# Group norm, 1x1 convolution, gated two-branch spatial filters, fuse, residual add

A Trainium2 kernel in raw Bass, and a series of changes to it. Each change is traced through the code, then its result is given.

Each of 32 images is handled in seven groups of eight rows, and `x_ring` holds two images while the sync engine loads ahead and stores behind. The tensor engine convolves x with norm-scaled weights into `f_bank`, transposes the rectified result into `ft_bank`, applies the spatial taps as band matrices that accumulate in `odd_bank` and `even_bank`, and fuses the bands into three `y_bank` buffers. The scalar engine rounds the high halves of x, of the transposed tiles and of the band sums, gpsimd forms the low halves of x, and the vector engine forms the other low halves, adds results into `x_ring` and computes the next image's statistics. Counting semaphores order the engines, with waits computed from image and group numbers. `ft_hi` and `ft_lo` have two parities, and groups 6 and 0 of consecutive images both use parity 0.

## The inputs

The reference program's inputs, by name, type and shape:

~~~text
x: float32 [32, 512, 56, 56]
L0_conv_W_conv: float32 [128, 512]
L0_conv_b_conv: float32 [128]
L0_conv_wk: float32 [25]
L0_conv_bk: float32 [25]
L0_conv_wck: float32 []
L0_conv_bck: float32 []
L0_conv_wk2: float32 [9]
L0_conv_bk2: float32 [9]
L0_conv_wck2: float32 []
L0_conv_bck2: float32 []
L0_conv_W_fuse: float32 [256, 128]
L0_conv_b_fuse: float32 [256]
~~~

## The kernel

This version passes the check below.

~~~python
from contextlib import ExitStack
import concourse.bass as bass
from concourse import mybir
ALU = mybir.AluOpType
ACT = mybir.ActivationFunctionType
AX = mybir.AxisListType
F32 = mybir.dt.float32
F32R = mybir.dt.float32r
F16 = mybir.dt.float16
U32 = mybir.dt.uint32
P = 128
N, C, H, W = 32, 512, 56, 56
CM = 128
CT = C // P
CPG = 16
EPS = 1e-5
K1, K2 = 5, 3
HALO = 2
HW = H * W
GROUP_ROWS = 8
GROUPS = H // GROUP_ROWS
CHUNK = GROUP_ROWS * W
BAND_ROWS = GROUP_ROWS // 2
BAND = BAND_ROWS * W
TILE_ROWS, TILE_COLS = 4, 28
TILE = TILE_ROWS * TILE_COLS
ROW_BLOCKS = GROUP_ROWS // TILE_ROWS
COL_BLOCKS = W // TILE_COLS
TILES = ROW_BLOCKS * COL_BLOCKS
WIN_ROWS = TILE_ROWS + 2 * HALO
WIN_COLS = TILE_COLS + 2 * HALO
WIN = WIN_ROWS * WIN_COLS
RING = 2 * GROUPS
AHEAD = RING - 1
CHUNKS = N * GROUPS
Y_BANK = (0, 1, 2, 0)
Y_BANK_BAND = (1, 2)
Y_START = 1
BN = 6
Y_STEP = CT
Y_EDGE = CT // 2
Y_IMAGE = Y_STEP * (GROUPS - 1) + 2 * Y_EDGE
O_IMAGE = 2 * GROUPS
VAR_AT, PAIR_AT, GAIN_AT = 2 * CT, 16, P
NORM_STEPS = 10
ODD, EVEN, TAIL = range(3)
SPLIT = 2.0 ** 11
TOP = 2.0 ** 14
XN_MAX = (CPG * HW) ** 0.5
XN_MEAN_MAX = CPG ** 0.5
TINY = 2.0 ** -60
def window(q):
    left, right = TILE_COLS * q - HALO, TILE_COLS * (q + 1) + HALO
    lo, hi = max(left, 0), min(right, W)
    return lo, hi, lo - left, hi - left
def share(b, band_row):
    top = TILE_ROWS * b - HALO
    lo, hi = max(top, band_row), min(top + WIN_ROWS, band_row + BAND_ROWS)
    return lo - band_row, lo - top, hi - lo
def build(nc, x, w_conv, b_conv, wk, bk, wck, bck, wk2, bk2, wck2, bck2, w_fuse, b_fuse, out):
    x_chunks = x.rearrange("n (t p) h w -> n p t (h w)", p=P)
    out_chunks = out.rearrange("n (t p) h w -> n p t (h w)", p=P)
    with ExitStack() as ctx:
        def sb(name, shape, dt=F32):
            return ctx.enter_context(nc.sbuf_tensor(name, shape, dt))
        def bank(name):
            return ctx.enter_context(nc.psum_tensor(name, [P, 512], F32))
        def sem(name):
            return ctx.enter_context(nc.semaphore(name))
        x_ring = sb("x_ring", [P, CT, RING * CHUNK])
        x_hi = sb("x_hi", [P, CT, CHUNK], F32R)
        x_lo = sb("x_lo", [P, CT, CHUNK], F32R)
        f_row = sb("f_row", [P, COL_BLOCKS, ROW_BLOCKS * TILE])
        gft = sb("gft", [P, TILES * CM])
        gain_rows = sb("gain_rows", [P, CM])
        gain_diag = sb("gain_diag", [P, CM])
        scaled_shift = sb("scaled_shift", [P, WIN])
        ft_hi = sb("ft_hi", [P, 2, 2, TILES * CM], F16)
        ft_lo = sb("ft_lo", [P, 2, 2, TILES * CM], F16)
        o_hi = sb("o_hi", [P, 3, 2, BAND], F32R)
        o_lo = sb("o_lo", [P, 3, 2, BAND], F32R)
        band_hi = sb("band_hi", [P, 2, 2, WIN], F16)
        band_lo = sb("band_lo", [P, 2, 2, WIN], F16)
        band_hi_down = sb("band_hi_down", [P, 2, 2, WIN], F16)
        band_f32 = sb("band_f32", [P, 2, 2, WIN])
        shifts = sb("shifts", [P, WIN_ROWS + 2 * HALO, WIN_COLS + 2 * HALO])
        wconv_raw = sb("wconv_raw", [P, C])
        wfuse_raw = sb("wfuse_raw", [P, 2, CM])
        wconv_t = sb("wconv_t", [P, CT, CM])
        wn = sb("wn", [P, CT, CM])
        wn_hi = sb("wn_hi", [P, CT, CM], F32R)
        wn_lo = sb("wn_lo", [P, CT, CM], F32R)
        wfuse_t = sb("wfuse_t", [P, 2, P])
        wfuse_hi = sb("wfuse_hi", [P, 2, P], F32R)
        wfuse_lo = sb("wfuse_lo", [P, 2, P], F32R)
        ident = sb("ident", [P, P])
        group_avg = sb("group_avg", [P, P])
        ones = sb("ones", [P, P])
        T1, T2 = K1 * K1, K2 * K2
        KC = 2 * T1 + 2 * T2 + 4
        taps_row = sb("taps_row", [1, KC])
        taps = sb("taps", [P, KC])
        tap_coef = sb("tap_coef", [P, 2, T1 + T2])
        bconv = sb("bconv", [P, 1])
        bfuse = sb("bfuse", [P, 2])
        stats = sb("stats", [P, CT, GROUPS * BN])
        chan = sb("chan", [P, CT, 2])
        grp = sb("grp", [P, CT, 2])
        dev = sb("dev", [P, CT])
        dev2 = sb("dev2", [P, CT])
        var = sb("var", [P, CT])
        std = sb("std", [P, CT])
        rstd = sb("rstd", [P, CT])
        newton = sb("newton", [P, CT])
        rvec = sb("rvec", [P, CT])
        shift_pair = sb("shift_pair", [P, CT, 2])
        wsq = sb("wsq", [P, C])
        wnorm2 = sb("wnorm2", [P, C // CPG])
        wnorm = sb("wnorm", [P, C // CPG])
        wreach = sb("wreach", [P, 1])
        babs = sb("babs", [P, 1])
        bound = sb("bound", [P, 4])
        tap_abs = sb("tap_abs", [P, 2, T1 + T2])
        f_scale = sb("f_scale", [P, 1])
        tap_scale = sb("tap_scale", [P, 1])
        o_scale = sb("o_scale", [P, 1])
        bias_f = sb("bias_f", [P, 1])
        gain = sb("gain", [P, 1])
        odd_bank = bank("odd_bank")
        even_bank = bank("even_bank")
        f_bank = bank("f_bank")
        ft_bank = bank("ft_bank")
        y_bank = [bank("y_bank0"), bank("y_bank1"), bank("y_bank2")]
        small_bank = bank("small_bank")
        def band_view(b):
            return b[:, 0:2 * BAND].rearrange("p (k r w) -> p k r w", k=2, w=W)
        odd_v, even_v = band_view(odd_bank), band_view(even_bank)
        def band_columns(b):
            return b[:, 0:2 * BAND].rearrange("p (k n) -> p k n", k=2)
        first_loaded = [sem(f"first_loaded{k}") for k in range(GROUPS)]
        x_loaded = sem("x_loaded")
        y_stored = sem("y_stored")
        params_loaded = sem("params_loaded")
        masks_zeroed = sem("masks_zeroed")
        masks_ready = sem("masks_ready")
        setup_mm = sem("setup_mm")
        wconv_ready = sem("wconv_ready")
        wfuse_ready = sem("wfuse_ready")
        wnorm2_ready = sem("wnorm2_ready")
        wnorm_ready = sem("wnorm_ready")
        bands_ready = sem("bands_ready")
        dve_chain = sem("dve_chain")
        norm_step = sem("norm_step")
        stats_done = sem("stats_done")
        chan_ready = sem("chan_ready")
        grp_done = sem("grp_done")
        dev_ready = sem("dev_ready")
        var_ready = sem("var_ready")
        std_ready = sem("std_ready")
        pair_ready = sem("pair_ready")
        pair_done = sem("pair_done")
        wn_ready = sem("wn_ready")
        bias_ready = sem("bias_ready")
        gain_ready = sem("gain_ready")
        gain_done = sem("gain_done")
        gain_rows_ready = sem("gain_rows_ready")
        coef_ready = sem("coef_ready")
        bands2_step = sem("bands2_step")
        bands2_ready = sem("bands2_ready")
        xh_ready = sem("xh_ready")
        xl_ready = sem("xl_ready")
        f_done = sem("f_done")
        f_ready = sem("f_ready")
        t_done = sem("t_done")
        gft_ready = sem("gft_ready")
        fth_ready = sem("fth_ready")
        ftl_ready = sem("ftl_ready")
        odd_done = sem("odd_done")
        even_done = sem("even_done")
        oh_ready = sem("oh_ready")
        ol_ready = sem("ol_ready")
        y_done = sem("y_done")
        y_added = sem("y_added")
        block = ctx.enter_context(nc.Block())
        def slot(n):
            return (n % 2) * HW
        def group_no(n, j):
            return GROUPS * n + j
        def odd_split(n, j):
            return O_IMAGE * n + 2 * j + 2
        def even_split(n, j):
            return O_IMAGE * n + 2 * j + 1
        def y_no(n, j, t):
            return Y_IMAGE * n + Y_STEP * (j - 1) + Y_EDGE + t + 1
        def y_first(n, t):
            return Y_IMAGE * n + t + 1
        def loaded(n, j):
            return 16 * (group_no(n, j) - GROUPS + 1)
        @block.sync
        def _(sp):
            def load(n, j, signal):
                at = (GROUPS * n + j) * CHUNK
                sp.dma_start(x_ring[:, :, at:at + CHUNK],
                             x_chunks[n, :, :, j * CHUNK:(j + 1) * CHUNK]).then_inc(signal, 16)
            load(0, 0, first_loaded[0])
            sp.dma_start(wconv_raw[:, :], w_conv).then_inc(params_loaded, 16)
            sp.dma_start(wfuse_raw[:, :, :], w_fuse.rearrange("(h p) c -> p h c", p=P)).then_inc(params_loaded, 16)
            sp.dma_start(bconv[:, :], b_conv.rearrange("(p a) -> p a", a=1)).then_inc(params_loaded, 16)
            for h in range(2):
                sp.dma_start(bfuse[:, h:h + 1], b_fuse[h * P:(h + 1) * P].rearrange("(p a) -> p a", a=1))\
                    .then_inc(params_loaded, 16)
            at = 0
            for v, size in ((wk, T1), (bk, T1), (wk2, T2), (bk2, T2), (wck, 1), (bck, 1), (wck2, 1), (bck2, 1)):
                sp.dma_start(taps_row[:, at:at + size], v.rearrange("(a n) -> a n", a=1)).then_inc(params_loaded, 16)
                at += size
            for k in range(1, GROUPS):
                load(0, k, first_loaded[k])
            for k in range(GROUPS, AHEAD):
                load(1, k - GROUPS, x_loaded)
                sp.wait_ge(x_loaded, loaded(1, k - GROUPS))
            START = 16 * (AHEAD - GROUPS)
            sp.sem_inc(y_stored, START)
            def store(k, earlier=True):
                n, j = k // GROUPS, k % GROUPS
                if isinstance(k, int) and k == CHUNKS - 1:
                    sp.wait_ge(y_added, Y_START + Y_IMAGE * N)
                else:
                    sp.wait_ge(y_added, Y_START + y_no(n, j + 1, Y_STEP - 1))
                if earlier:
                    sp.wait_ge(y_stored, 16 * k + START)
                    sp.wait_ge(x_loaded, 16 * k + START if loads else START + 16 * (CHUNKS - AHEAD))
                sp.dma_start(out_chunks[n, :, :, bass.ds(j * CHUNK, CHUNK)],
                             x_ring[:, :, bass.ds((k % RING) * CHUNK, CHUNK)]).then_inc(y_stored, 16)
            def load_ahead(k):
                m = k + AHEAD
                sp.dma_start(x_ring[:, :, bass.ds((m % RING) * CHUNK, CHUNK)],
                             x_chunks[m // GROUPS, :, :, bass.ds(m % GROUPS * CHUNK, CHUNK)]).then_inc(x_loaded, 16)
            loads = True
            store(0, earlier=False)
            load_ahead(0)
            with sp.Fori(1, CHUNKS - AHEAD) as k:
                store(k)
                load_ahead(k)
            loads = False
            with sp.Fori(CHUNKS - AHEAD, CHUNKS - 1) as k:
                store(k)
            store(CHUNKS - 1)
            sp.wait_ge(y_stored, START + 16 * CHUNKS)
        @block.gpsimd
        def _(pool):
            pool.memset(ident[:, :], 0.0).then_inc(masks_zeroed, 1)
            pool.memset(shifts[:, :, :], 0.0).then_inc(masks_zeroed, 1)
            pool.memset(group_avg[:, :], 1.0 / CPG).then_inc(masks_zeroed, 1)
            pool.memset(ones[:, :], 1.0).then_inc(masks_ready, 1)
            pool.wait_ge(masks_zeroed, 3)
            pool.affine_select(out=ident[:, :], in_=ident[:, :], compare_op=ALU.not_equal, fill=1.0,
                               base=0, pattern=[[-1, P]], channel_multiplier=1).then_inc(masks_ready, 1)
            inner = shifts[0:TILE, 2 * HALO:2 * HALO + TILE_ROWS, 2 * HALO:2 * HALO + TILE_COLS]
            pool.affine_select(out=inner, in_=inner, compare_op=ALU.not_equal, fill=1.0, base=0,
                               pattern=[[TILE_COLS, TILE_ROWS], [1, TILE_COLS]],
                               channel_multiplier=-1).then_inc(masks_ready, 1)
            ga = group_avg[:, :].rearrange("p (g e) -> p g e", e=CPG)
            pool.affine_select(out=ga, in_=ga, compare_op=ALU.is_ge, fill=0.0, base=0,
                               pattern=[[-CPG, P // CPG], [0, CPG]], channel_multiplier=1).then_inc(masks_zeroed, 1)
            pool.wait_ge(masks_zeroed, 4)
            pool.affine_select(out=ga, in_=ga, compare_op=ALU.is_ge, fill=0.0, base=CPG - 1,
                               pattern=[[CPG, P // CPG], [0, CPG]], channel_multiplier=-1).then_inc(masks_ready, 1)
            def split_x(n, j, at):
                for t in range(CT):
                    pool.wait_ge(xh_ready, CT * group_no(n, j) + t + 1)
                    pool.tensor_tensor(x_lo[:, t, :], x_ring[:, t, bass.ds(at, CHUNK)],
                                       x_hi[:, t, :].bitcast(F32), ALU.subtract).then_inc(xl_ready, 1)
            def image(n, final):
                here, there = pool.snap(slot(n)), pool.snap(slot(n + 1))
                split_x(n, 2, here + 2 * CHUNK)
                with pool.Fori(0, 4) as jj:
                    split_x(n, jj + 3, here + (jj + 3) * CHUNK)
                if not final:
                    split_x(n + 1, 0, there)
                    split_x(n + 1, 1, there + CHUNK)
            split_x(0, 0, 0)
            pool.wait_ge(coef_ready, 1)
            steps = 0
            scaled = scaled_shift[0:TILE, :].rearrange("p (r c) -> p r c", c=WIN_COLS)
            for tap in range(T2):
                dr, dc = 2 * (tap // K2), 2 * (tap % K2)
                view = shifts[0:TILE, dr:dr + WIN_ROWS, dc:dc + WIN_COLS]
                for ab in range(2):
                    acc = band_f32[0:TILE, ab, 1, :].rearrange("p (r c) -> p r c", c=WIN_COLS)
                    coef = tap_coef[0:TILE, ab, T1 + tap:T1 + tap + 1]
                    pool.tensor_scalar(acc if tap == 0 else scaled, view, coef, None, ALU.mult)\
                        .then_inc(bands2_step, 1)
                    steps += 1
                    pool.wait_ge(bands2_step, steps)
                    if tap > 0:
                        ins = pool.tensor_tensor(acc, acc, scaled, ALU.add)
                        ins.then_inc(bands2_step, 1)
                        steps += 1
                        pool.wait_ge(bands2_step, steps)
            pool.memset(scaled_shift[:, 0:1], 0.0).then_inc(bands2_ready, 1)
            split_x(0, 1, CHUNK)
            with pool.Fori(0, N - 1) as n:
                image(n, False)
            image(N - 1, True)
        @block.scalar
        def _(act):
            def root(n):
                act.wait_ge(var_ready, n + 1)
                nc.scalar.activation(std[:, :], var[:, :], ACT.Sqrt).then_inc(std_ready, 1)
            def round_x(at, tiles):
                for t in tiles:
                    nc.scalar.activation(x_hi[:, t, :], x_ring[:, t, bass.ds(at, CHUNK)],
                                         ACT.Copy).then_inc(xh_ready, 1)
            def make_f(g):
                act.wait_ge(f_done, g + 1)
                by_rows = f_bank[:, 0:CHUNK].rearrange("p (r q c) -> p r q c", q=COL_BLOCKS, c=TILE_COLS)
                by_tiles = f_row[:, :, :].rearrange("p q (r c) -> p r q c", c=TILE_COLS)
                nc.scalar.activation(by_tiles, by_rows, ACT.Relu,
                                     bias=bias_f[:, 0:1], scale=f_scale[:, 0:1]).then_inc(f_ready, 1)
            def round_ft(g, parity):
                act.wait_ge(t_done, g + 1)
                nc.scalar.activation(ft_hi[0:TILE, parity, 0, :], ft_bank[0:TILE, :],
                                     ACT.Copy, scale=1.0 / SPLIT).then_inc(fth_ready, 1)
            def round_gft(g, parity):
                act.wait_ge(gft_ready, g + 1)
                nc.scalar.activation(ft_hi[0:TILE, parity, 1, :], gft[0:TILE, :],
                                     ACT.Copy, scale=1.0 / SPLIT).then_inc(fth_ready, 1)
            def round_band(b, to):
                nc.scalar.activation(o_hi[:, to, :, :], band_columns(b), ACT.Copy,
                                     scale=o_scale[:, 0:1]).then_inc(oh_ready, 1)
            def step(n, j, parity, here, there, first=False, last=False, norm=None, more=True):
                g = group_no(n, j)
                if not first:
                    act.wait_ge(odd_done, g)
                    round_band(odd_bank, ODD)
                act.wait_ge(even_done, g + 1)
                round_band(even_bank, EVEN)
                if not more:
                    act.wait_ge(odd_done, g + 1)
                    round_band(odd_bank, TAIL)
                    return
                if last:
                    act.wait_ge(bias_ready, n + 2)
                    ahead = there + CHUNK
                else:
                    ahead = there if norm else here + (j + 2) * CHUNK
                make_f(g + 1)
                if last or norm:
                    act.wait_ge(x_loaded, loaded(n + 1, 1 if last else 0))
                rounds = norm is not False
                if rounds:
                    round_x(ahead, (0,))
                round_ft(g + 1, parity)
                if norm:
                    root(n + 1)
                if last:
                    act.wait_ge(odd_done, g + 1)
                    round_band(odd_bank, TAIL)
                if rounds:
                    round_x(ahead, (1, 2))
                round_gft(g + 1, parity)
                if rounds:
                    round_x(ahead, (3,))
            def image(n, final):
                here, there = act.snap(slot(n)), act.snap(slot(n + 1))
                step(n, 0, 1, here, there, first=True)
                with act.Fori(0, 2) as jj:
                    step(n, 2 * jj + 1, 0, here, there)
                    step(n, 2 * jj + 2, 1, here, there)
                step(n, 5, 0, here, there, norm=not final)
                step(n, 6, 0, here, there, last=True, more=not final)
            act.wait_ge(wnorm2_ready, 1)
            nc.scalar.activation(wnorm[:, :], wnorm2[:, :], ACT.Sqrt).then_inc(wnorm_ready, 1)
            act.wait_ge(first_loaded[0], 16)
            round_x(0, range(CT))
            root(0)
            act.wait_ge(bias_ready, 1)
            make_f(0)
            act.wait_ge(first_loaded[1], 16)
            round_x(CHUNK, range(CT))
            round_ft(0, 0)
            round_gft(0, 0)
            with act.Fori(0, N - 1) as n:
                image(n, False)
            image(N - 1, True)
        @block.vector
        def _(dve):
            links = [0]
            def link(ins):
                links[0] += 1
                ins.then_inc(dve_chain, 1)
                dve.wait_ge(dve_chain, links[0])
            nc.vector.memset(newton[:, :], 0.0).then_inc(y_added, Y_START)
            dve.wait_ge(setup_mm, 1)
            link(nc.vector.tensor_copy(taps[:, :], small_bank[:, 0:KC]))
            s = 2 * T1 + 2 * T2
            for at, a0, b0, T, k in ((0, 0, T1, T1, s), (T1, 2 * T1, 2 * T1 + T2, T2, s + 2)):
                nc.vector.tensor_scalar(tap_coef[:, 1, at:at + T], taps[:, a0:a0 + T], taps[:, k:k + 1],
                                        None, ALU.mult)
                link(nc.vector.tensor_scalar(tap_coef[:, 0, at:at + T], taps[:, b0:b0 + T], taps[:, k:k + 1],
                                             taps[:, k + 1:k + 2], ALU.mult, ALU.add))
            link(nc.vector.tensor_tensor(wsq[:, :], wconv_raw[:, :], wconv_raw[:, :], ALU.mult))
            nc.vector.tensor_reduce(wnorm2[:, :], wsq[:, :].rearrange("p (g e) -> p g e", e=CPG),
                                    AX.X, ALU.add).then_inc(wnorm2_ready, 1)
            link(nc.vector.tensor_scalar(babs[:, :], bconv[:, :], -1.0, None, ALU.mult))
            link(nc.vector.tensor_tensor(babs[:, :], babs[:, :], bconv[:, :], ALU.max))
            dve.wait_ge(wnorm_ready, 1)
            link(nc.vector.tensor_reduce(wreach[:, :], wnorm[:, :], AX.X, ALU.add))
            link(nc.vector.tensor_scalar(bound[:, 0:1], wreach[:, :], XN_MEAN_MAX, babs[:, 0:1], ALU.mult, ALU.add))
            link(nc.vector.tensor_scalar(bound[:, 1:2], wreach[:, :], XN_MAX, babs[:, 0:1], ALU.mult, ALU.add))
            link(nc.vector.tensor_scalar(bound[:, 0:1], bound[:, 0:1], 1.0, None, ALU.max))
            link(nc.vector.tensor_scalar(bound[:, 2:3], bound[:, 1:2], bound[:, 0:1], TINY, ALU.mult, ALU.max))
            link(nc.vector.tensor_scalar(tap_abs[:, :, :], tap_coef[:, :, :], -1.0, None, ALU.mult))
            link(nc.vector.tensor_tensor(tap_abs[:, :, :], tap_abs[:, :, :], tap_coef[:, :, :], ALU.max))
            link(nc.vector.tensor_reduce(bound[:, 3:4], tap_abs[:, :, :].rearrange("p a t -> p (a t)"),
                                         AX.X, ALU.max))
            link(nc.vector.tensor_scalar(bound[:, 3:4], bound[:, 3:4], TINY, None, ALU.max))
            link(nc.vector.tensor_scalar(bound[:, 2:4].bitcast(U32), bound[:, 2:4].bitcast(U32), 0x7F800000,
                                         None, ALU.bitwise_and))
            link(nc.vector.reciprocal(bound[:, 0:2], bound[:, 2:4]))
            nc.vector.tensor_scalar(f_scale[:, :], bound[:, 0:1], TOP * SPLIT, None, ALU.mult)
            nc.vector.tensor_scalar(o_scale[:, :], bound[:, 2:3], 1.0 / TOP, bound[:, 3:4], ALU.mult, ALU.mult)
            link(nc.vector.tensor_scalar(tap_scale[:, :], bound[:, 1:2], TOP, None, ALU.mult))
            link(nc.vector.tensor_scalar(o_scale[:, :], o_scale[:, :], 1.0 / TOP, None, ALU.mult))
            nc.vector.tensor_scalar(tap_coef[:, :, :], tap_coef[:, :, :], tap_scale[:, 0:1], None,
                                    ALU.mult).then_inc(coef_ready, 1)
            dve.wait_ge(coef_ready, 1)
            dve.wait_ge(setup_mm, 2)
            nc.vector.tensor_copy(wconv_t[:, :, :],
                                  y_bank[0][:, :].rearrange("p (t o) -> p t o", t=CT)).then_inc(wconv_ready, 1)
            dve.wait_ge(setup_mm, 3)
            link(nc.vector.tensor_copy(wfuse_t[:, :, :], y_bank[1][:, 0:2 * P].rearrange("p (h o) -> p h o", h=2)))
            link(nc.vector.tensor_copy(wfuse_hi[:, :, :], wfuse_t[:, :, :]))
            nc.vector.tensor_tensor(wfuse_lo[:, :, :], wfuse_t[:, :, :], wfuse_hi[:, :, :].bitcast(F32),
                                    ALU.subtract).then_inc(wfuse_ready, 1)
            def channel_stats(at, k, tiles=range(CT)):
                for t in tiles:
                    ins = nc.vector.bn_stats(stats[:, t, bass.ds(BN * k, BN)], x_ring[:, t, bass.ds(at, CHUNK)])
                return ins
            def small(ins, n, k):
                ins.then_inc(norm_step, 1)
                dve.wait_ge(norm_step, NORM_STEPS * n + k)
            def norm_channels(n):
                dve.wait_ge(stats_done, 2 * n + 2)
                nc.vector.memset(newton[:, :], 0.0)
                for t in range(CT):
                    ins = nc.vector.bn_aggr(chan[:, t, :], stats[:, t, :])
                ins.then_inc(chan_ready, 1)
            def norm_deviations(n):
                dve.wait_ge(grp_done, 2 * n + 1)
                small(nc.vector.tensor_copy(grp[:, :, :], small_bank[:, 0:2 * CT].rearrange("p (t s) -> p t s", s=2)),
                      n, 1)
                small(nc.vector.tensor_tensor(dev[:, :], chan[:, :, 0], grp[:, :, 0], ALU.subtract), n, 2)
                nc.vector.tensor_tensor(dev2[:, :], dev[:, :], dev[:, :], ALU.mult).then_inc(dev_ready, 1)
            def norm_variance(n):
                dve.wait_ge(grp_done, 2 * n + 2)
                nc.vector.scalar_tensor_tensor(var[:, :], small_bank[:, VAR_AT:VAR_AT + CT], EPS, grp[:, :, 1],
                                               ALU.add, ALU.add).then_inc(var_ready, 1)
            def norm_factors(n):
                dve.wait_ge(std_ready, n + 1)
                small(nc.vector.reciprocal(rstd[:, :], std[:, :]), n, 3)
                small(nc.vector.tensor_tensor(newton[:, :], rstd[:, :], rstd[:, :], ALU.mult), n, 4)
                small(nc.vector.tensor_tensor(newton[:, :], newton[:, :], var[:, :], ALU.mult), n, 5)
                small(nc.vector.tensor_scalar(newton[:, :], newton[:, :], -0.5, 1.5, ALU.mult, ALU.add), n, 6)
                small(nc.vector.tensor_tensor(rvec[:, :], newton[:, :], rstd[:, :], ALU.mult), n, 7)
                nc.vector.scalar_tensor_tensor(shift_pair[:, :, 0], grp[:, :, 0], -1.0, rvec[:, :],
                                               ALU.mult, ALU.mult)
                nc.vector.tensor_tensor(shift_pair[:, :, 1], dev[:, :], rvec[:, :], ALU.mult).then_inc(pair_ready, 1)
            def norm_weights(n):
                for t in range(CT):
                    ins = nc.vector.tensor_scalar(wn[:, t, :], wconv_t[:, t, :], rvec[:, t:t + 1], None, ALU.mult)
                small(ins, n, 8)
                small(nc.vector.tensor_copy(wn_hi[:, :, :], wn[:, :, :]), n, 9)
                nc.vector.tensor_tensor(wn_lo[:, :, :], wn[:, :, :], wn_hi[:, :, :].bitcast(F32),
                                        ALU.subtract).then_inc(wn_ready, 1)
            def norm_biases(n):
                dve.wait_ge(pair_done, n + 1)
                nc.vector.tensor_scalar(bias_f[:, :], small_bank[:, PAIR_AT:PAIR_AT + 1], bconv[:, 0:1],
                                        f_scale[:, 0:1], ALU.add, ALU.mult).then_inc(bias_ready, 1)
                small(nc.vector.tensor_scalar(gain[:, :], small_bank[:, PAIR_AT + 1:PAIR_AT + 2], bconv[:, 0:1],
                                              0.0, ALU.add, ALU.max), n, 10)
                nc.vector.tensor_scalar(gain_diag[:, :], ident[:, :], gain[:, 0:1], None,
                                        ALU.mult).then_inc(gain_ready, 1)
            def norm_gain(n):
                dve.wait_ge(gain_done, n + 1)
                nc.vector.tensor_copy(gain_rows[:, :], small_bank[:, GAIN_AT:GAIN_AT + CM]).then_inc(gain_rows_ready, 1)
                dve.wait_ge(gain_rows_ready, n + 1)
            for j in range(GROUPS):
                dve.wait_ge(first_loaded[j], 16)
                ins = channel_stats(j * CHUNK, j)
            ins.then_inc(stats_done, 2)
            norm_channels(0)
            norm_deviations(0)
            norm_variance(0)
            norm_factors(0)
            norm_weights(0)
            norm_biases(0)
            norm_gain(0)
            for tap in range(T1):
                dr, dc = tap // K1, tap % K1
                view = shifts[0:TILE, dr:dr + WIN_ROWS, dc:dc + WIN_COLS]
                for ab in range(2):
                    acc = band_f32[0:TILE, ab, 0, :].rearrange("p (r c) -> p r c", c=WIN_COLS)
                    coef = tap_coef[0:TILE, ab, tap:tap + 1]
                    if tap == 0:
                        ins = nc.vector.tensor_scalar(acc, view, coef, None, ALU.mult)
                    else:
                        ins = nc.vector.scalar_tensor_tensor(acc, view, coef, acc, ALU.mult, ALU.add)
                link(ins)
            dve.wait_ge(bands2_ready, 1)
            link(nc.vector.tensor_copy(band_hi[0:TILE, :, :, :], band_f32[0:TILE, :, :, :]))
            nc.vector.tensor_scalar(band_hi_down[0:TILE, :, :, :], band_hi[0:TILE, :, :, :], 1.0 / SPLIT,
                                    None, ALU.mult)
            nc.vector.tensor_tensor(band_lo[0:TILE, :, :, :], band_f32[0:TILE, :, :, :],
                                    band_hi[0:TILE, :, :, :], ALU.subtract).then_inc(bands_ready, 1)
            def rest_of_band(b, to, value):
                dve.wait_ge(oh_ready, value)
                nc.vector.scalar_tensor_tensor(o_lo[:, to, :, :], band_columns(b), o_scale[:, 0:1],
                                               o_hi[:, to, :, :].bitcast(F32),
                                               ALU.mult, ALU.subtract).then_inc(ol_ready, 1)
            def rest_of_ft(g, parity):
                dve.wait_ge(fth_ready, 2 * g + 1)
                gains = gain_rows[0:TILE, :].rearrange("p (a c) -> p a c", a=1).broadcast_to([TILE, TILES, CM])
                nc.vector.tensor_tensor(gft[0:TILE, :].rearrange("p (t c) -> p t c", c=CM),
                                        ft_bank[0:TILE, :].rearrange("p (t c) -> p t c", c=CM), gains,
                                        ALU.mult).then_inc(gft_ready, 1)
                nc.vector.scalar_tensor_tensor(ft_lo[0:TILE, parity, 0, :], ft_hi[0:TILE, parity, 0, :], -SPLIT,
                                               ft_bank[0:TILE, :], ALU.mult, ALU.add).then_inc(ftl_ready, 1)
            def rest_of_gft(g, parity):
                dve.wait_ge(fth_ready, 2 * g + 2)
                nc.vector.scalar_tensor_tensor(ft_lo[0:TILE, parity, 1, :], ft_hi[0:TILE, parity, 1, :], -SPLIT,
                                               gft[0:TILE, :], ALU.mult, ALU.add).then_inc(ftl_ready, 1)
            def add_y(n, j, tiles, at):
                for t in tiles:
                    dve.wait_ge(y_done, y_no(n, j, t))
                    xs = x_ring[:, t, bass.ds(at, CHUNK)]
                    nc.vector.scalar_tensor_tensor(xs, y_bank[Y_BANK[t]][:, 0:CHUNK], bfuse[:, t % 2:t % 2 + 1],
                                                   xs, ALU.add, ALU.add).then_inc(y_added, 1)
            def add_y_band(done, at):
                for h in range(2):
                    dve.wait_ge(y_done, done[h])
                    xs = x_ring[:, h:h + 3:2, bass.ds(at, BAND)]
                    nc.vector.scalar_tensor_tensor(xs, band_columns(y_bank[Y_BANK_BAND[h]]), bfuse[:, h:h + 1],
                                                   xs, ALU.add, ALU.add).then_inc(y_added, 1)
            def next_stats(n, there, k, tiles=range(CT)):
                dve.wait_ge(x_loaded, loaded(n + 1, k))
                return channel_stats(there + k * CHUNK, k, tiles)
            def image(n, final):
                here, there = dve.snap(slot(n)), dve.snap(slot(n + 1))
                rest_of_band(even_bank, EVEN, even_split(n, 0))
                if not final:
                    next_stats(n, there, 0)
                rest_of_ft(group_no(n, 1), 1)
                rest_of_gft(group_no(n, 1), 1)
                add_y_band((y_first(n, 0), y_first(n, 1)), here)
                with dve.Fori(0, 2) as jj:
                    for odd in (1, 0):
                        j = 2 * jj + (1 if odd else 2)
                        at = here + j * CHUNK - BAND
                        rest_of_band(odd_bank, ODD, odd_split(n, j - 1))
                        rest_of_band(even_bank, EVEN, even_split(n, j))
                        if not final:
                            next_stats(n, there, 3 * jj + (1 if odd else 3))
                        rest_of_ft(group_no(n, j) + 1, 1 - odd)
                        add_y(n, j, (0, 1), at)
                        rest_of_gft(group_no(n, j) + 1, 1 - odd)
                        add_y(n, j, (2, 3), at)
                        if not final:
                            ins = next_stats(n, there, 3 * jj + 2, (0, 1) if odd else (2, 3))
                            if not odd:
                                ins.then_inc(stats_done, 1)
                if not final:
                    norm_channels(n + 1)
                rest_of_band(odd_bank, ODD, odd_split(n, 4))
                rest_of_band(even_bank, EVEN, even_split(n, 5))
                if not final:
                    norm_deviations(n + 1)
                    norm_variance(n + 1)
                rest_of_ft(group_no(n, 6), 0)
                add_y(n, 5, (0,), here + 5 * CHUNK - BAND)
                if not final:
                    norm_factors(n + 1)
                add_y(n, 5, (1,), here + 5 * CHUNK - BAND)
                rest_of_gft(group_no(n, 6), 0)
                if not final:
                    norm_weights(n + 1)
                add_y(n, 5, (2, 3), here + 5 * CHUNK - BAND)
                rest_of_band(odd_bank, ODD, odd_split(n, 5))
                if not final:
                    norm_biases(n + 1)
                rest_of_band(even_bank, EVEN, even_split(n, 6))
                if not final:
                    norm_gain(n + 1)
                    rest_of_ft(group_no(n + 1, 0), 0)
                add_y(n, 6, (0, 1), here + 6 * CHUNK - BAND)
                rest_of_band(odd_bank, TAIL, odd_split(n, 6))
                add_y(n, 6, (2,), here + 6 * CHUNK - BAND)
                if not final:
                    rest_of_gft(group_no(n + 1, 0), 0)
                add_y(n, 6, (3,), here + 6 * CHUNK - BAND)
                add_y_band((y_no(n, GROUPS, 0), y_no(n, GROUPS, 1)), here + HW - BAND)
            rest_of_ft(0, 0)
            rest_of_gft(0, 0)
            with dve.Fori(0, N - 1) as n:
                image(n, False)
            image(N - 1, True)
        @block.tensor
        def _(pe):
            def three(dst, w, m, start, stop):
                nc.tensor.matmul(dst, w[0], m[0], start=start, stop=False)
                nc.tensor.matmul(dst, w[0], m[1], start=False, stop=False)
                return nc.tensor.matmul(dst, w[1], m[0], start=False, stop=stop)
            pe.wait_ge(params_loaded, 16 * 13)
            pe.wait_ge(masks_ready, 4)
            nc.tensor.matmul(small_bank[:, 0:KC], ones[0:1, :], taps_row[:, :], start=True, stop=True)\
                .then_inc(setup_mm, 1)
            for t in range(CT):
                ins = nc.tensor.transpose(y_bank[0][:, t * CM:(t + 1) * CM], wconv_raw[:, t * P:(t + 1) * P],
                                          ident[:, :])
            ins.then_inc(setup_mm, 1)
            for h in range(2):
                ins = nc.tensor.transpose(y_bank[1][:, h * P:(h + 1) * P], wfuse_raw[:, h, :], ident[:, :])
            ins.then_inc(setup_mm, 1)
            def average_channels(n):
                pe.wait_ge(chan_ready, n + 1)
                nc.tensor.matmul(small_bank[:, 0:2 * CT], group_avg[:, :], chan[:, :, :],
                                 start=True, stop=True).then_inc(grp_done, 1)
            def average_deviations(n):
                pe.wait_ge(dev_ready, n + 1)
                nc.tensor.matmul(small_bank[:, VAR_AT:VAR_AT + CT], group_avg[:, :], dev2[:, :],
                                 start=True, stop=True).then_inc(grp_done, 1)
            def conv_of_pair(n):
                pe.wait_ge(pair_ready, n + 1)
                for t in range(CT):
                    ins = nc.tensor.matmul(small_bank[:, PAIR_AT:PAIR_AT + 2], wconv_t[:, t, :], shift_pair[:, t, :],
                                           start=t == 0, stop=t == CT - 1)
                ins.then_inc(pair_done, 1)
            def spread_gain(n):
                pe.wait_ge(gain_ready, n + 1)
                nc.tensor.matmul(small_bank[:, GAIN_AT:GAIN_AT + CM], ones[:, :], gain_diag[:, :],
                                 start=True, stop=True).then_inc(gain_done, 1)
            def conv_in(g):
                if not isinstance(g, int) or g > 0:
                    pe.wait_ge(f_ready, g)
                for t in range(CT):
                    pe.wait_ge(xl_ready, CT * g + t + 1)
                    ins = three(f_bank[:, 0:CHUNK], (wn_hi[:, t, :], wn_lo[:, t, :]),
                                (x_hi[:, t, :], x_lo[:, t, :]), t == 0, t == CT - 1)
                ins.then_inc(f_done, 1)
            def transposes(g):
                pe.wait_ge(f_ready, g + 1)
                for q in range(COL_BLOCKS):
                    for b in range(ROW_BLOCKS):
                        t = ROW_BLOCKS * q + b
                        ins = nc.tensor.transpose(ft_bank[0:TILE, t * CM:(t + 1) * CM],
                                                  f_row[:, q, b * TILE:(b + 1) * TILE], ident[:, :])
                ins.then_inc(t_done, 1)
            def bands(view, band_row, parity, factors=(0, 1), fresh=False):
                pieces = [(a, q, b) for a in factors for q in range(COL_BLOCKS) for b in range(ROW_BLOCKS)
                          if share(b, band_row)[2] > 0]
                for a, q, b in pieces:
                    to_row, win_row, rows = share(b, band_row)
                    lo, hi, c0, c1 = window(q)
                    t = ROW_BLOCKS * q + b
                    dst = view[:, :, to_row:to_row + rows, lo:hi]
                    fh, fl = [v[0:TILE, parity, a, t * CM:(t + 1) * CM] for v in (ft_hi, ft_lo)]
                    bh, bl, bh_down = [v[0:TILE, a, :, :].rearrange("p k (r c) -> p k r c", c=WIN_COLS)
                                       [:, :, win_row:win_row + rows, c0:c1] for v in (band_hi, band_lo, band_hi_down)]
                    first, last = fresh and (a, q, b) == pieces[0], (a, q, b) == pieces[-1]
                    nc.tensor.matmul(dst, fh, bh, start=first, stop=False, skip_group_check=True)
                    nc.tensor.matmul(dst, fh, bl, start=False, stop=False, skip_group_check=True)
                    ins = nc.tensor.matmul(dst, fl, bh_down, start=False, stop=last, skip_group_check=True)
                return ins
            def fuse(n, j, tiles):
                for t in tiles:
                    if t == 0:
                        pe.wait_ge(y_added, Y_START + y_no(n, j, 0) - 1)
                    elif t == 3:
                        pe.wait_ge(y_added, Y_START + y_no(n, j, 0))
                    h = t % 2
                    m = [o[:, ODD:EVEN + 1, t // 2, :] for o in (o_hi, o_lo)]
                    three(y_bank[Y_BANK[t]][:, 0:CHUNK], (wfuse_hi[:, h, :], wfuse_lo[:, h, :]), m,
                          True, True).then_inc(y_done, 1)
            def fuse_band(free, slot):
                for h in range(2):
                    pe.wait_ge(y_added, free[h])
                    m = [o[:, slot, :, :] for o in (o_hi, o_lo)]
                    three(y_bank[Y_BANK_BAND[h]][:, 0:CHUNK], (wfuse_hi[:, h, :], wfuse_lo[:, h, :]), m,
                          True, True).then_inc(y_done, 1)
            def step(n, j, parity, first=False, last=False, norm=False, more=True):
                g = group_no(n, j)
                if not first:
                    pe.wait_ge(ftl_ready, 2 * g + 1)
                    bands(odd_v, -BAND_ROWS, parity, (0,))
                    bands(even_v, 0, parity, (0,))
                pe.wait_ge(ftl_ready, 2 * g + 2)
                if not first:
                    bands(odd_v, -BAND_ROWS, parity, (1,)).then_inc(odd_done, 1)
                bands(even_v, 0, parity, (1,)).then_inc(even_done, 1)
                if more:
                    if last:
                        conv_of_pair(n + 1)
                        pe.wait_ge(wn_ready, n + 2)
                    conv_in(g + 1)
                    if last:
                        spread_gain(n + 1)
                if norm:
                    average_channels(n + 1)
                if not first:
                    pe.wait_ge(ol_ready, odd_split(n, j - 1))
                bands(odd_v, BAND_ROWS, parity, (0,), fresh=True)
                if norm:
                    average_deviations(n + 1)
                if more:
                    transposes(g + 1)
                ins = bands(odd_v, BAND_ROWS, parity, (1,))
                if last:
                    ins.then_inc(odd_done, 1)
                pe.wait_ge(ol_ready, even_split(n, j))
                if not first:
                    fuse(n, j, range(CT) if last else (0, 1))
                if not last:
                    bands(even_v, 2 * BAND_ROWS, parity, fresh=True)
                if first:
                    fuse_band((Y_START + y_first(n, -1),) * 2, EVEN)
                elif last:
                    if more:
                        first_share_of_f(n + 1)
                    pe.wait_ge(ol_ready, odd_split(n, j))
                    fuse_band((Y_START + y_no(n, j, 1), Y_START + y_no(n, j, 2)), TAIL)
                else:
                    fuse(n, j, (2, 3))
            def first_share_of_f(n):
                pe.wait_ge(ftl_ready, 2 * group_no(n, 0) + 1)
                bands(even_v, 0, 0, (0,), fresh=True)
            def image(n, final):
                step(n, 0, 0, first=True)
                with pe.Fori(0, 2) as jj:
                    step(n, 2 * jj + 1, 1)
                    step(n, 2 * jj + 2, 0)
                step(n, 5, 1, norm=not final)
                step(n, 6, 0, last=True, more=not final)
            average_channels(0)
            average_deviations(0)
            conv_of_pair(0)
            spread_gain(0)
            pe.wait_ge(wn_ready, 1)
            conv_in(0)
            transposes(0)
            pe.wait_ge(wfuse_ready, 1)
            pe.wait_ge(bands_ready, 1)
            first_share_of_f(0)
            with pe.Fori(0, N - 1) as n:
                image(n, False)
            image(N - 1, True)
_INS = ["x"] + ["L0_conv_" + k for k in
                ("W_conv", "b_conv", "wk", "bk", "wck", "bck", "wk2", "bk2", "wck2", "bck2", "W_fuse", "b_fuse")]
def kernel(**inputs):
    import numpy as _np
    import concourse.bacc as _bacc
    from concourse import mybir as _mybir
    from concourse.bass_utils import run_bass_kernel_spmd as _run
    nc = _bacc.Bacc("TRN2", target_bir_lowering=False, num_devices=1)
    arrays, args = {}, []
    for name in _INS:
        a = _np.ascontiguousarray(inputs[name])
        a = a.reshape(a.shape or (1,))
        arrays[f"in_{name}_dram"] = a
        args.append(nc.dram_tensor(f"in_{name}_dram", a.shape, _mybir.dt.from_np(a.dtype), kind="ExternalInput").ap())
    shape = tuple(inputs["x"].shape)
    args.append(nc.dram_tensor("out_0_dram", shape, _mybir.dt.float32, kind="ExternalOutput").ap())
    build(nc, *args)
    r = _run(nc, [arrays], core_ids=[0])
    return r.results[0]["out_0_dram"]
~~~

## The check

Each version is built for the chip and then run in the instruction-level simulator with its race detector on. The run must end, and the outputs must be finite and agree with the reference within bounds. A version can fail by a data race (a PSUM bank conflict among them), a semaphore race, a deadlock, NaN or inf, wrong values, a read of memory that it has not written, or a refusal by the build. The simulator fills memory that was never written with NaN and refuses most reads of bytes that still belong to an earlier tile.

## Change 1, to the kernel above

~~~diff
--- before.py
+++ after.py
@@ -589,15 +589,13 @@
                 if not final:
                     norm_biases(n + 1)
                 rest_of_band(even_bank, EVEN, even_split(n, 6))
+                rest_of_band(odd_bank, TAIL, odd_split(n, 6))
                 if not final:
                     norm_gain(n + 1)
+                add_y(n, 6, range(CT), here + 6 * CHUNK - BAND)
+                if not final:
                     rest_of_ft(group_no(n + 1, 0), 0)
-                add_y(n, 6, (0, 1), here + 6 * CHUNK - BAND)
-                rest_of_band(odd_bank, TAIL, odd_split(n, 6))
-                add_y(n, 6, (2,), here + 6 * CHUNK - BAND)
-                if not final:
                     rest_of_gft(group_no(n + 1, 0), 0)
-                add_y(n, 6, (3,), here + 6 * CHUNK - BAND)
                 add_y_band((y_no(n, GROUPS, 0), y_no(n, GROUPS, 1)), here + HW - BAND)
             rest_of_ft(0, 0)
             rest_of_gft(0, 0)
@@ -689,10 +687,10 @@
                           True, True).then_inc(y_done, 1)
             def step(n, j, parity, first=False, last=False, norm=False, more=True):
                 g = group_no(n, j)
+                pe.wait_ge(ftl_ready, 2 * g + 1)
                 if not first:
-                    pe.wait_ge(ftl_ready, 2 * g + 1)
                     bands(odd_v, -BAND_ROWS, parity, (0,))
-                    bands(even_v, 0, parity, (0,))
+                bands(even_v, 0, parity, (0,), fresh=first)
                 pe.wait_ge(ftl_ready, 2 * g + 2)
                 if not first:
                     bands(odd_v, -BAND_ROWS, parity, (1,)).then_inc(odd_done, 1)
~~~

The change makes the vector engine finish `TAIL` and all four `add_y(n, 6, ...)` tiles before `rest_of_ft` of the next image, and makes `step` run the factor-0 `even_v` bands on first steps too. Two things are to be checked: whether `even_bank` holds that factor-0 share exactly once alongside `first_share_of_f`, and whether `first_share_of_f(n + 1)` can get `ftl_ready` without `add_y` needing later tensor work.

`first_share_of_f(n + 1)` waits for `ftl_ready` at `2 * group_no(n, 0) + 1` of its own image and issues factor 0 into `even_v`; the first `step` of that image waits for the same count and issues the same four pieces with `fresh=first`. They cover rows 0 to 3 and columns 0:30 and 26:56. The first matmul's start flag clears the written bits of the whole bank, as the Trainium skill's page on PSUM states, so each element is overwritten before it accumulates. One share remains when factor 1 is added, and `round_band(even_bank, EVEN)` waits for `even_done` after that.

The adds of group 6 wait for `y_done` from `fuse(n, j, range(CT))`, which stands before `first_share_of_f(n + 1)`. That `fuse` needs `ol_ready` 14n+13 and group 5's adds; tile 3 needs tile 0's add. `TAIL` needs `odd_done`, and the scalar engine rounds it before `round_gft`. `spread_gain` needs `gain_ready`, raised earlier by `norm_biases`. The adds therefore finish, `rest_of_ft` raises `ftl_ready`, and `first_share_of_f` proceeds.

Verdict: it passes the check.

Result: the version passed the check.

## Change 2, to the kernel above

~~~diff
--- before.py
+++ after.py
@@ -724,8 +724,6 @@
                 if first:
                     fuse_band((Y_START + y_first(n, -1),) * 2, EVEN)
                 elif last:
-                    if more:
-                        first_share_of_f(n + 1)
                     pe.wait_ge(ol_ready, odd_split(n, j))
                     fuse_band((Y_START + y_no(n, j, 1), Y_START + y_no(n, j, 2)), TAIL)
                 else:
~~~

The change removes the call of `first_share_of_f(n + 1)` from the last `step` of each image, leaving only the call for image 0. Two things are to be checked: whether `even_bank` still receives a fresh start and the factor-0 bands for every later image's first group, and whether `ol_ready` and `ftl_ready` still order the next writes of `even_bank` after its last reads.

`first_share_of_f(0)` stands before the image loop and serves image 0. In `step(n, 0, 0, first=True)`, `if not first:` skips `bands(even_v, 0, parity, (0,))`; what runs is `bands(even_v, 0, parity, (1,))` with `fresh` False, so all its matmuls have `start=False`. The preceding step 6 also skips `bands(even_v, 2 * BAND_ROWS, parity, fresh=True)`, because of `if not last`. Step 6 wrote all 448 columns of the band, so their written bits are set, and the Trainium skill's page on PSUM states that such a matmul adds there. For each later image `even_bank` then holds the previous image's group-6 sums plus factor 1, and factor 0 is missing.

The order itself holds: step 6 waits for `ol_ready` at `even_split(n, j)`, 14n+13, which follows both readers of the bank, and the next step waits for `ftl_ready` at `2 * g + 2`.

So there is no race, only a wrong sum. `round_band(even_bank, EVEN)`, `fuse_band` and `add_y_band` carry it into rows 0 to 3 of images 1 to 31.

Verdict: it gives wrong values.

Result: the version gave wrong values.

~~~text
output 0 (32, 512, 56, 56): relative error 4.353e-02 (under 2e-2 is asked for); farthest at (7, 177, 0, 47): 1.6383159160614014 for 0.4264787435531616
~~~

## Change 3, on top of change 1

~~~diff
--- before.py
+++ after.py
@@ -307,8 +307,8 @@
             def root(n):
                 act.wait_ge(var_ready, n + 1)
                 nc.scalar.activation(std[:, :], var[:, :], ACT.Sqrt).then_inc(std_ready, 1)
-            def round_x(at, tiles):
-                for t in tiles:
+            def round_x(at):
+                for t in range(CT):
                     nc.scalar.activation(x_hi[:, t, :], x_ring[:, t, bass.ds(at, CHUNK)],
                                          ACT.Copy).then_inc(xh_ready, 1)
             def make_f(g):
@@ -321,7 +321,6 @@
                 act.wait_ge(t_done, g + 1)
                 nc.scalar.activation(ft_hi[0:TILE, parity, 0, :], ft_bank[0:TILE, :],
                                      ACT.Copy, scale=1.0 / SPLIT).then_inc(fth_ready, 1)
-            def round_gft(g, parity):
                 act.wait_ge(gft_ready, g + 1)
                 nc.scalar.activation(ft_hi[0:TILE, parity, 1, :], gft[0:TILE, :],
                                      ACT.Copy, scale=1.0 / SPLIT).then_inc(fth_ready, 1)
@@ -335,32 +334,26 @@
                     round_band(odd_bank, ODD)
                 act.wait_ge(even_done, g + 1)
                 round_band(even_bank, EVEN)
-                if not more:
+                if last:
+                    if more:
+                        act.wait_ge(bias_ready, n + 2)
+                        make_f(g + 1)
                     act.wait_ge(odd_done, g + 1)
                     round_band(odd_bank, TAIL)
-                    return
-                if last:
-                    act.wait_ge(bias_ready, n + 2)
-                    ahead = there + CHUNK
+                    if more:
+                        act.wait_ge(x_loaded, loaded(n + 1, 1))
+                        round_x(there + CHUNK)
+                elif norm is None:
+                    make_f(g + 1)
+                    round_x(here + (j + 2) * CHUNK)
                 else:
-                    ahead = there if norm else here + (j + 2) * CHUNK
-                make_f(g + 1)
-                if last or norm:
-                    act.wait_ge(x_loaded, loaded(n + 1, 1 if last else 0))
-                rounds = norm is not False
-                if rounds:
-                    round_x(ahead, (0,))
-                round_ft(g + 1, parity)
-                if norm:
-                    root(n + 1)
-                if last:
-                    act.wait_ge(odd_done, g + 1)
-                    round_band(odd_bank, TAIL)
-                if rounds:
-                    round_x(ahead, (1, 2))
-                round_gft(g + 1, parity)
-                if rounds:
-                    round_x(ahead, (3,))
+                    make_f(g + 1)
+                    if norm:
+                        act.wait_ge(x_loaded, loaded(n + 1, 0))
+                        round_x(there)
+                        root(n + 1)
+                if more:
+                    round_ft(g + 1, parity)
             def image(n, final):
                 here, there = act.snap(slot(n)), act.snap(slot(n + 1))
                 step(n, 0, 1, here, there, first=True)
@@ -372,14 +365,13 @@
             act.wait_ge(wnorm2_ready, 1)
             nc.scalar.activation(wnorm[:, :], wnorm2[:, :], ACT.Sqrt).then_inc(wnorm_ready, 1)
             act.wait_ge(first_loaded[0], 16)
-            round_x(0, range(CT))
+            round_x(0)
             root(0)
             act.wait_ge(bias_ready, 1)
             make_f(0)
             act.wait_ge(first_loaded[1], 16)
-            round_x(CHUNK, range(CT))
+            round_x(CHUNK)
             round_ft(0, 0)
-            round_gft(0, 0)
             with act.Fori(0, N - 1) as n:
                 image(n, False)
             image(N - 1, True)
@@ -695,25 +687,23 @@
                 if not first:
                     bands(odd_v, -BAND_ROWS, parity, (1,)).then_inc(odd_done, 1)
                 bands(even_v, 0, parity, (1,)).then_inc(even_done, 1)
+                if norm:
+                    average_channels(n + 1)
                 if more:
                     if last:
-                        conv_of_pair(n + 1)
                         pe.wait_ge(wn_ready, n + 2)
                     conv_in(g + 1)
-                    if last:
-                        spread_gain(n + 1)
                 if norm:
-                    average_channels(n + 1)
+                    average_deviations(n + 1)
                 if not first:
                     pe.wait_ge(ol_ready, odd_split(n, j - 1))
-                bands(odd_v, BAND_ROWS, parity, (0,), fresh=True)
-                if norm:
-                    average_deviations(n + 1)
+                ins = bands(odd_v, BAND_ROWS, parity, fresh=True)
+                if last:
+                    ins.then_inc(odd_done, 1)
+                    if more:
+                        spread_gain(n + 1)
                 if more:
                     transposes(g + 1)
-                ins = bands(odd_v, BAND_ROWS, parity, (1,))
-                if last:
-                    ins.then_inc(odd_done, 1)
                 pe.wait_ge(ol_ready, even_split(n, j))
                 if not first:
                     fuse(n, j, range(CT) if last else (0, 1))
@@ -722,15 +712,12 @@
                 if first:
                     fuse_band((Y_START + y_first(n, -1),) * 2, EVEN)
                 elif last:
-                    if more:
-                        first_share_of_f(n + 1)
                     pe.wait_ge(ol_ready, odd_split(n, j))
                     fuse_band((Y_START + y_no(n, j, 1), Y_START + y_no(n, j, 2)), TAIL)
                 else:
                     fuse(n, j, (2, 3))
-            def first_share_of_f(n):
-                pe.wait_ge(ftl_ready, 2 * group_no(n, 0) + 1)
-                bands(even_v, 0, 0, (0,), fresh=True)
+                if norm:
+                    conv_of_pair(n + 1)
             def image(n, final):
                 step(n, 0, 0, first=True)
                 with pe.Fori(0, 2) as jj:
@@ -747,7 +734,6 @@
             transposes(0)
             pe.wait_ge(wfuse_ready, 1)
             pe.wait_ge(bands_ready, 1)
-            first_share_of_f(0)
             with pe.Fori(0, N - 1) as n:
                 image(n, False)
             image(N - 1, True)
~~~

The change merges `round_gft` into `round_ft`, regroups `round_x`, drops `first_share_of_f`, and moves `conv_of_pair`, `spread_gain`, `transposes` and the averages within the tensor `step`. Two things are to be checked: whether `conv_of_pair(n + 1)` at the end of step 5 gets `pair_ready` without a circular wait, and whether parity-0 `ft_hi` and `ft_lo` are rewritten only after step 6's `bands` have read them.

`conv_of_pair(n + 1)` waits for `pair_ready`, raised at the end of `norm_factors(n + 1)`. Before that, the vector engine passes `rest_of_ft(group_no(n, 6), 0)`, `add_y(n, 5, (0,), ...)` and `std_ready`. The first needs `transposes(g + 1)` and `round_ft`, which follows `root(n + 1)`; `root` needs `norm_variance`, fed by `average_deviations(n + 1)`. The second needs `fuse(n, j, (0, 1))`. All this tensor work precedes `conv_of_pair` in step 5, and `fuse` of tile 3 needs tile 0's add, which precedes `norm_factors`. `pair_done` is awaited later, in `norm_biases`. The waits form no circle.

In step 6 the last reads of parity 0 are `bands(odd_v, BAND_ROWS, parity, fresh=True)`, issued before `transposes(g + 1)`. Matmuls start and complete in program order, as the Trainium skill's TensorE page states. `round_ft(g + 1, parity)` waits for `t_done` at g+2 before both writes of `ft_hi`, and `rest_of_ft` and `rest_of_gft` wait for `fth_ready` before writing `ft_lo`. Both buffers change after their reads, and the next step restarts `even_v` with `fresh=first`.

Verdict: it passes the check.

Result: the version passed the check.

## Change 4, on top of change 3

~~~diff
--- before.py
+++ after.py
@@ -569,10 +569,9 @@
                     norm_deviations(n + 1)
                     norm_variance(n + 1)
                 rest_of_ft(group_no(n, 6), 0)
-                add_y(n, 5, (0,), here + 5 * CHUNK - BAND)
+                add_y(n, 5, (0, 1), here + 5 * CHUNK - BAND)
                 if not final:
                     norm_factors(n + 1)
-                add_y(n, 5, (1,), here + 5 * CHUNK - BAND)
                 rest_of_gft(group_no(n, 6), 0)
                 if not final:
                     norm_weights(n + 1)
~~~

The change moves `add_y` of group 5's tile 1 ahead of `norm_factors(n + 1)`, joining it with tile 0. Two things are to be checked: whether `y_done` for tile 1 is reached without the tensor engine first needing `pair_ready` from `norm_factors`, and whether the `y_added` counts that `fuse` and the stores wait for still stand for the same tiles.

In step 5 the tensor engine issues `transposes(g + 1)`, waits for `ol_ready` at `even_split(n, 5)`, 14n+11, then issues `fuse(n, j, (0, 1))`, the even bands, `fuse(n, j, (2, 3))` and last `conv_of_pair(n + 1)`, where the wait for `pair_ready` stands. In `fuse`, tile 0 waits for group 4's adds, which the vector loop has made, and tile 1 has no wait. `ol_ready` 14n+11 comes from `rest_of_band(even_bank, EVEN, even_split(n, 5))`, above `norm_deviations`. The averages before it use `chan_ready` and `dev_ready`, also raised above, and `transposes(g + 1)` uses `f_ready` from `make_f(g + 1)`, which the scalar engine issues before `root(n + 1)`. `y_done` 28n+20, tile 1's count, therefore arrives without `norm_factors`.

`y_added` grows by one per tile, in the order 0, 1, 2, 3, and `norm_factors` contains no increment of it. Tile 0 still brings it to 28n+20, the value that `fuse` of tile 3 awaits before reusing `y_bank[0]`. Tile 3 brings it to 28n+23, which the store of chunk 4 and the first `fuse` of group 6 await. Each count stands for the same tile, so neither `y_bank` reuse nor a store runs early.

Verdict: it passes the check.

Result: the version passed the check.

## Change 5, on top of change 3

~~~diff
--- before.py
+++ after.py
@@ -553,8 +553,8 @@
                         rest_of_band(even_bank, EVEN, even_split(n, j))
                         if not final:
                             next_stats(n, there, 3 * jj + (1 if odd else 3))
+                        add_y(n, j, (0, 1), at)
                         rest_of_ft(group_no(n, j) + 1, 1 - odd)
-                        add_y(n, j, (0, 1), at)
                         rest_of_gft(group_no(n, j) + 1, 1 - odd)
                         add_y(n, j, (2, 3), at)
                         if not final:
@@ -569,10 +569,9 @@
                     norm_deviations(n + 1)
                     norm_variance(n + 1)
                 rest_of_ft(group_no(n, 6), 0)
-                add_y(n, 5, (0,), here + 5 * CHUNK - BAND)
+                add_y(n, 5, (0, 1), here + 5 * CHUNK - BAND)
                 if not final:
                     norm_factors(n + 1)
-                add_y(n, 5, (1,), here + 5 * CHUNK - BAND)
                 rest_of_gft(group_no(n, 6), 0)
                 if not final:
                     norm_weights(n + 1)
~~~

The change moves `add_y(n, j, (0, 1), at)` ahead of `rest_of_ft` in the vector loop, and group 5's tile 1 ahead of `norm_factors(n + 1)`. Two things are to be checked: whether `fuse(n, j, (0, 1))` can signal `y_done` before `rest_of_ft` of the next group raises `gft_ready` and `ftl_ready`, and whether group 5's tile 1 gets `y_done` without `pair_ready`.

In step j the tensor engine reaches `fuse(n, j, (0, 1))` after `conv_in(g + 1)`, `transposes(g + 1)` and the wait for `even_split(n, j)`. `conv_in` needs x rounded in scalar step j-1, before that step's `round_ft`. `transposes` need `make_f(g + 1)`, which the scalar engine issues before `round_ft(g + 1, parity)`, where `gft_ready` of group g+1 is awaited. `ol_ready` comes from the two `rest_of_band` calls above the moved add. Tile 0's `y_added` wait asks for the previous group's adds, or for `add_y_band` at j = 1. `ftl_ready` of group g+1 is awaited at the start of step j+1. Thus `y_done` precedes `rest_of_ft`, which runs next and feeds both waiters.

For group 5, `fuse(n, j, (0, 1))` stands before `conv_of_pair(n + 1)`, which holds the `pair_ready` wait. Its `ol_ready` count, 14n+11, is raised before `norm_deviations`, and tile 1 has no wait of its own in `fuse`. `y_done` 28n+20 is reached, `norm_factors` follows, and the tiles are still added in the order 0, 1, 2, 3.

Verdict: it passes the check.

Result: the version passed the check.
